# A change to a kernel

A Trainium2 kernel in raw Bass for eight cores. Each change is traced through the code before it is run; then its result is given, and at the end why.

## The inputs

From the reference program:

~~~python
kernel_name = 'mk_seq_postln_d1_jaxref_2048_bd54ba'
def setup_inputs(seed: int = 0):
    np.random.seed(seed)
    _w = jnp.asarray
    def _L0_attn_setup():
        import jax, jax.numpy as jnp
        import numpy as np
        B, T, D = (4, 2048, 2048)
        HS, NH, NG = (128, 16, 4)
        R = NH // NG
        key = jax.random.key(seed)
        ks = jax.random.split(key, 8)
        s = 0.02
        return {'x': jax.random.normal(ks[0], (B, T, D), dtype=jnp.float32), 'WQ': jax.random.normal(ks[1], (HS * NH, D), dtype=jnp.float32) * s, 'bQ': jax.random.normal(ks[2], (HS * NH,), dtype=jnp.float32) * s, 'WK': jax.random.normal(ks[3], (HS * NG, D), dtype=jnp.float32) * s, 'bK': jax.random.normal(ks[4], (HS * NG,), dtype=jnp.float32) * s, 'WV': jax.random.normal(ks[5], (HS * NG, D), dtype=jnp.float32) * s, 'bV': jax.random.normal(ks[6], (HS * NG,), dtype=jnp.float32) * s, 'proj': jax.random.normal(ks[7], (HS * NH, D), dtype=jnp.float32) * s}
    _L0_attn_in = _L0_attn_setup()
    def _L0_ffn_setup():
        import jax, jax.numpy as jnp
        import numpy as np
        HIDDEN = 2048
        INTER = 5632
        B, S = (2, 2048)
        def _ternary(key, shape):
            return jax.random.randint(key, shape, -1, 2).astype(jnp.float32)
        key = jax.random.key(seed)
        ks = jax.random.split(key, 7)
        x = jax.random.normal(ks[0], (B, S, HIDDEN), dtype=jnp.float32)
        gate_w = _ternary(ks[1], (INTER, HIDDEN))
        up_w = _ternary(ks[2], (INTER, HIDDEN))
        down_w = _ternary(ks[3], (HIDDEN, INTER))
        gate_s = jax.random.uniform(ks[4], (INTER,), minval=0.01, maxval=0.1, dtype=jnp.float32)
        up_s = jax.random.uniform(ks[5], (INTER,), minval=0.01, maxval=0.1, dtype=jnp.float32)
        down_s = jax.random.uniform(ks[6], (HIDDEN,), minval=0.01, maxval=0.1, dtype=jnp.float32)
        return {'x': x, 'gate_w': gate_w, 'up_w': up_w, 'down_w': down_w, 'gate_s': gate_s, 'up_s': up_s, 'down_s': down_s}
    _L0_ffn_in = _L0_ffn_setup()
    _d = {
        "L0_attn_x": _L0_attn_in["x"],
        "L0_attn_WQ": _L0_attn_in["WQ"],
        "L0_attn_bQ": _L0_attn_in["bQ"],
        "L0_attn_WK": _L0_attn_in["WK"],
        "L0_attn_bK": _L0_attn_in["bK"],
        "L0_attn_WV": _L0_attn_in["WV"],
        "L0_attn_bV": _L0_attn_in["bV"],
        "L0_attn_proj": _L0_attn_in["proj"],
        "L0_ffn_gate_w": _L0_ffn_in["gate_w"],
        "L0_ffn_up_w": _L0_ffn_in["up_w"],
        "L0_ffn_down_w": _L0_ffn_in["down_w"],
        "L0_ffn_gate_s": _L0_ffn_in["gate_s"],
        "L0_ffn_up_s": _L0_ffn_in["up_s"],
        "L0_ffn_down_s": _L0_ffn_in["down_s"],
    }
    _x0 = _d["L0_attn_x"]
    _d["L0_attn_x"] = jax.random.normal(jax.random.fold_in(jax.random.key(seed), 1), (2, 4096, 2048), dtype=_x0.dtype)
    del _x0
    return _d
~~~

## The kernel

This version passes the check below. Parts that the changes do not touch are left out, as marked.

~~~python
import math
import numpy as np
import ml_dtypes
import concourse.bass as bass
import concourse.mybir as mybir
from concourse.bass_utils import run_bass_kernel_spmd
F32 = mybir.dt.float32
BF16 = mybir.dt.bfloat16
AF = mybir.ActivationFunctionType
OP = mybir.AluOpType
AX = mybir.AxisListType
D = 2048
CT = 16
DQ = 512
T = 4096
NQ = 1024
NT = 8
IT = 44
HI = 6
# ... lines 20 to 24 left out
class Prog:
# ... lines 26 to 36 left out
    def op(self, eng, fn, waits=(), inc=True):
        name = self.sem(self.own[eng]) if inc else None
        self.q[eng].append((fn, [w for w in waits if w is not None], name, 1))
# ... lines 40 to 43 left out
    def pe(self, fn, waits=(), inc=False):
        return self.op("tensor", fn, waits, inc)
    def ve(self, fn, waits=(), inc=True):
        return self.op("vector", fn, waits, inc)
    def se(self, fn, waits=(), inc=True):
        return self.op("scalar", fn, waits, inc)
    def dma(self, eng, fn, sem, waits=()):
        name = self.sem(sem)
        self.q[eng].append((fn, [w for w in waits if w is not None], name, 16))
        self.cnt[name] += 16
        return (name, self.cnt[name])
    def wait(self, eng, waits):
        self.q[eng].append((None, [w for w in waits if w is not None], None, 0))
    def emit(self):
        with self.nc.Block() as blk:
            for eng, items in self.q.items():
                def body(e, items=items):
                    seen = {}
                    for fn, waits, name, k in items:
                        for s, v in waits:
# ... lines 64 to 73 left out
def build_program():
# ... lines 75 to 77 left out
    xT = din("xT", [NT, 128, CT, 512])
# ... lines 79 to 81 left out
    wvd = din("wvd", [128, CT, DQ])
# ... lines 83 to 90 left out
    gsd = din("gsd", [128, IT])
    usd = din("usd", [128, IT])
    dsd = din("dsd", [1, D])
    mskd = din("mskd", [128, 512], BF16)
    idbd = din("idbd", [128, 128], BF16)
    outd = nc.dram_tensor("outd", [NQ, D], F32, kind="ExternalOutput").ap()
    x1fd = nc.dram_tensor("x1fd", [NQ, D], F32, kind="Internal").ap()
    out_r = outd.rearrange("(q p) o -> q p o", p=128)
    x1f_r = x1fd.rearrange("(q p) o -> q p o", p=128)
    x1f_c = x1fd.rearrange("(q p) o -> p q o", p=128)
    def sb(name, shape, dt, kb):
        return nc.alloc_sbuf_tensor_at(name, [128] + shape, dt, offset=BASE + int(kb * KB))
    kT = [sb("kT%d" % j, [4, 512], BF16, 80 + 8 * j) for j in range(HI)]
    vv = [sb("vv%d" % j, [4, 512], BF16, kb) for j, kb in enumerate((84, 92, 100, 108, 116, 124, 16, 20))]
    wkn = sb("wkn", [4, D], BF16, 0)
    qw = sb("qw", [CT, 256], BF16, 24)
    wk = sb("wk", [CT, DQ], BF16, 0)
    wv = sb("wv", [CT, DQ], BF16, 64)
# ... lines 109 to 115 stand in the diff
    qn = sb("qn", [DQ], BF16, 205)
    LSC = sb("lsc", [4, 512], F32, 24)
    LPP = [sb("lpp0", [4, 512], BF16, 184), sb("lpp1", [3, 512], BF16, 188)]
    LZN = sb("lzn", [512], BF16, 191)
    USC = sb("usc_", [8, 512], F32, 152)
    UPP = sb("upp", [8, 512], BF16, 184)
    UZN = sb("uzn", [512], BF16, 78)
    x1b = sb("x1b", [D], BF16, 74)
    y1 = [sb("y1%d" % i, [D], F32, kb) for i, kb in enumerate((168, 176, 152, 160))]
    pt = [sb("pt%d" % i, [4, 128], BF16, 192 + i) for i in range(4)]
    zT = [sb("zT%d" % i, [4, 128], BF16, 196 + i) for i in range(4)]
    x1T = [sb("x1T0", [CT, 512], BF16, 0), sb("x1T1", [CT, 512], BF16, 16)]
    gu = [sb("gu%d" % i, [2, CT, 128], BF16, 32 + 8 * i) for i in range(4)]
    hT = [sb("hT0", [IT, 512], BF16, 64), sb("hT1", [IT, 512], BF16, 108)]
    dT = [sb("dT%d" % i, [4, 512], BF16, 152 + 4 * i) for i in range(8)]
    sil = [sb("sil%d" % i, [512], F32, 200 + 2 * i) for i in range(2)]
    y2 = sb("y2", [NT, D], F32, 0)
    x1r = sb("x1r", [NT, 512], F32, 184)
    dsb = [sb("dsb0", [512], F32, 200), sb("dsb1", [512], F32, 202)]
    bvb = sb("bvb", [DQ], F32, 200)
    bqb = sb("bqb", [DQ], F32, 202)
    msk = sb("msk", [512], BF16, 204)
    o = 206.0
    def small(name, shape, dt=F32, size=4):
        nonlocal o
        t = sb(name, shape, dt, o)
        o += -(-math.prod(shape) * size // 32) * 32 / KB
        return t
    gsc = small("gsc", [IT])
    usc = small("usc", [IT])
    bkc = small("bkc", [4])
    bkh = small("bkh", [4, 2], BF16, 2)
# ... lines 148 to 151 left out
    mx = small("mx", [2, 8])
    nmx = small("nmx", [NT])
    sm = small("sm", [NT, 2])
    rec = small("rec", [NT])
    st = small("st", [2, 4, 6])
    mv = small("mv", [2, 2])
# ... lines 158 to 164 stand in the diff
    bank = [nc.alloc_psum_tensor("pb%d" % i, [128, 512], F32) for i in range(8)]
    bankb = [b[:].bitcast(BF16) for b in bank]
    P = Prog(nc)
    bf = [None] * 8
    t_wk, t_wv = [None] * CT, [None] * CT
    t_x = [[None] * CT for _ in range(NT)]
    def load_piece(dst, src, lo, hi, sem, table, waits=()):
        tk = P.dma("gpsimd", lambda e: e.dma_start(out=dst[:, lo:hi, :], in_=src[:, lo:hi, :]),
                   sem, waits)
        for ct in range(lo, hi):
# ... lines 175 to 188 stand in the diff
    const("bkc", bkc[:], bkd)
    const("bvb", bvb[:], bvr.broadcast_to([128, DQ]), [t_x[0][4]])
    const("bqr", stg[0][:], bqr.unsqueeze(0).broadcast_to([128, 4, DQ]), [t_x[1][15]])
    for nm, dst, src in (("bq16", bq16[:], bqd), ("idb", idb[:], idbd), ("msk", msk[:], mskd),
                         ("gsc", gsc[:], gsd), ("usc", usc[:], usd)):
        const(nm, dst, src)
# ... lines 195 to 198 left out
    def stage(src, table, i, dst, b, gate=None):
        tl = P.dma("sync", lambda e: e.dma_start(out=stg[b][:], in_=src), "stg%d" % b,
                   [t_stg[b], gate])
        fold_q.append((b, tl, table, i, dst))
    def fold():
        b, tl, table, i, dst = fold_q.pop(0)
        t1 = P.ve(lambda e: e.tensor_add(stg[b][:, 0:2, :], stg[b][:, 0:2, :], stg[b][:, 2:4, :]),
                  [tl])
        t_stg[b] = table[i] = P.ve(
# ... lines 208 to 210 left out
    def stage_wq(b, gate=None):
        nonlocal n_wq
        i = n_wq
        n_wq += 1
        stage(wqd[i], t_wq, i, wqs[:, i, :], b, gate)
# ... lines 216 to 221 left out
    def folds_wq(n):
        for _ in range(n):
            b = fold()
            if n_wq < CT:
                stage_wq(b)
            else:
                stage_pj(b)
    def folds_pj(n):
        for _ in range(n):
            b = fold()
            if n_pj < 16 and b < 2:
                stage_pj(b)
    t_kT = [[None] * 4 for _ in range(NT)]
    t_vv = [None] * 32
    t_own = [None] * 6
    t_qT = [None] * NT
    t_kv = [None] * NT
    def evac_k(j, dq, bk, tm):
        t_kT[j][dq] = bf[bk] = P.se(lambda e: e.activation(
            out=kT[j][:, dq, :], in_=bank[bk][:], func=AF.Identity,
            bias=bkc[:, dq:dq + 1]), [tm, t_c["bkc"]])
    def evac_v(j, sv, bk, tm):
        t_vv[j * 4 + sv] = bf[bk] = P.ve(lambda e: e.tensor_add(
# ... lines 245 to 255 stand in the diff
            tm = mm_k(j, dq, ct, bk, [t_x[j][ct], bf[bk] if ct == 0 else None], ct == CT - 1)
        evac_k(j, dq, bk, tm)
    def v_group(j, sv, bk):
        for ct in range(CT):
# ... lines 260 to 290 stand in the diff
                tm = P.pe(lambda e, ct=ct, dq=dq: e.matmul(
                    bank[dq][:], wqs[:, ct, dq * 128:(dq + 1) * 128], xown[:, ct, :],
                    start=(ct == 0), stop=(ct == CT - 1)),
                    [t_wq[ct], t_own[3], bf[dq]] if ct == 0 else [t_wq[ct]], ct == CT - 1)
                if ct == CT - 1:
                    t_qT[0] = bf[dq] = P.se(lambda e, dq=dq: e.activation(
                        out=qT[:, dq, 0:512], in_=bank[dq][:], func=AF.Identity,
                        bias=bqc[:, dq:dq + 1]), [tm, t_bqc])
        for i in range(1, 4):
            t_qT[i] = t_qT[0]
    t_qn = [None] * NT
# ... lines 302 to 308 stand in the diff
                start=(ct == 0), stop=(ct == CT - 1)),
                [bf[bk], t_wq[CT - 1], t_own[5]] if ct == 0 else (), ct == CT - 1)
        if i > 5:
            t_kv[i] = tm
        t_qn[i] = bf[bk] = P.ve(lambda e: e.tensor_add(qn[:], bank[bk][:], bqb[:]),
                                [tm, t_bqb, t_qn_free])
    def q_turn(i, bk):
        nonlocal t_qn_free
        for dq in range(4):
            tm = P.pe(lambda e, dq=dq: e.transpose(
                bankb[bk][:, dq * 128:(dq + 1) * 128], qn[:, dq * 128:(dq + 1) * 128],
                idb[:]), [bf[bk], t_qn[i], t_c["idb"]] if dq == 0 else (), dq == 3)
        t_qn_free = tm
# ... lines 322 to 343 stand in the diff
            t_bqc = P.ve(lambda e: e.tensor_reduce(bqc[:], bq16[:], axis=AX.X, op=OP.add),
                         [t_c["bq16"]])
            t_bqb = t_stg[0] = P.ve(
                lambda e: e.tensor_add(bqb[:], stg[0][:, 0, :], stg[0][:, 1, :]), [t])
            stage_wq(0)
        if j < 5:
            folds_wq([0, 3, 4, 4, 5][j])
        if j == 5:
            load_x(6, [t_kv[4], t_own[4], t_wq[14]])
            load_x(7, [t_kv[5], t_own[5]])
            t_wkn = [P.dma("gpsimd", lambda e, h=h: e.dma_start(
# ... lines 355 to 359 left out
    place = {i: m for m, i in enumerate(order)}
# ... lines 361 to 364 left out
    t_zn_free = None
    t_pt = [None] * 4
    t_zT = [None] * 4
    t_zTr = [None] * NT
    t_exp = [None] * NT
# ... lines 370 to 380 stand in the diff
                    bank[6][:, 2 * (i - HI):2 * (i - HI) + 2], qT[:, g, i * 128:(i + 1) * 128],
                    bkh[:, g, :], start=(g == 0), stop=(g == 3)),
                    [bf[6], t_bkh, t_qT[6], t_qT[7]] if i == 6 and g == 0 else (), i == 7 and g == 3)
        t_qb = bf[6] = P.ve(lambda e: e.tensor_reduce(
            qb[:], bank[6][:, 0:4].rearrange("p (i h) -> p i h", i=2), axis=AX.X, op=OP.add), [tm])
        for h in range(8):
            bk = (0, 1, 7)[h % 3]
            for d in (2 * h, 2 * h + 1):
                for g in range(4):
                    tm = P.pe(lambda e, d=d, g=g, bk=bk: e.matmul(
                        bank[bk][:, (d % 2) * 256:(d % 2 + 1) * 256],
                        wkn[:, g, d * 128:(d + 1) * 128], qT[:, g, HI * 128:NQ],
                        start=(g == 0), stop=(g == 3)),
                        [bf[bk], *t_wkn, t_qT[6], t_qT[7]] if d % 2 == 0 and g == 0 else (),
                        d % 2 == 1 and g == 3)
            dst = qw[:, 2 * h:2 * h + 2, :].rearrange("p d t -> p (d t)")
            if h % 2 == 0:
                t_a = bf[bk] = P.se(lambda e, dst=dst, bk=bk: e.activation(
                    out=dst, in_=bank[bk][:], func=AF.Copy), [tm, t_sc["l"]])
            else:
                t_b = bf[bk] = P.ve(lambda e, dst=dst, bk=bk: e.tensor_copy(dst, bank[bk][:]),
                                    [tm, t_sc["l"]])
        t_qw = t_a
        t_qw2.append(t_b)
    t_z = [None] * NT
    t_zn = [None] * NT
    t_x1b = [None] * NT
    t_xb_free = None
    t_st1 = [None] * NT
# ... lines 410 to 415 stand in the diff
    def sc_of(i):
        return (USC, "u") if i > 3 else (LSC, "l")
    def pp_of(i):
        return (UPP, "u") if i > 3 else (LPP[(3 - i) % 2], (3 - i) % 2)
    buf1 = [0, 1, 0, 1, 0, 1, 2, 3]
    def load_xq(m):
        i, b = order[m], buf1[m]
        w = [t_st1[order[m - 2]], t_x1b[order[m - 2]]] if 2 <= m < 6 else ([t_stg[b]] if m < 2 else [t_exp[4][-1]])
        t_xq[i] = P.dma("sync", lambda e: e.dma_start(out=y1[b][:], in_=xq[i]), "xq%d" % b,
                        [t for t in w if t is not None])
    def scores(i):
# ... lines 427 to 433 stand in the diff
                for dq in range(4):
                    tm = P.pe(lambda e, c=c, dq=dq, bk=bk: e.matmul(
                        bank[bk][:], qT[:, dq, i * 128:(i + 1) * 128], kT[c][:, dq, :],
                        start=(dq == 0), stop=(dq == 3 and c < i)),
                        [bf[bk], t_qT[i], t_kT[c][3]] if dq == 0 else (), dq == 3 and c < i)
# ... lines 439 to 445 stand in the diff
                tm = P.pe(lambda e, bk=bk: e.matmul(
                    bank[bk][:], idb[:], msk[:], start=False, stop=True), [t_c["msk"], t_c["idb"]], True)
            tv = bf[bk] = P.ve(lambda e, c=c, bk=bk: e.tensor_scalar(
                out=buf[:, i - c, :], in0=bank[bk][:],
                scalar1=qb[:, i - HI:i - HI + 1] if c >= HI else 0.0, scalar2=None,
                op0=OP.add, op1=OP.max, accum_out=mx[:, b, c:c + 1]),
                [tm, t_sc.get(key), t_qb if c >= HI else None])
        tn = P.ve(lambda e: e.tensor_reduce(
            nmx[:, i:i + 1], mx[:, b, 0:i + 1], axis=AX.X, op=OP.max, negate=True), [tv])
        t_nm[i] = tn
        t_last_sc[i] = tm
    def softmax(i):
        buf, key = sc_of(i)
        pb, pkey = pp_of(i)
        tn = t_nm[i]
        n = i + 1
        cuts = [(0, (n + 1) // 2, 0), ((n + 1) // 2, n, 1)] if n > 2 else [(0, n, 0)]
        te = []
        for lo, hi, h in cuts:
            te.append(P.se(lambda e, lo=lo, hi=hi, h=h: e.activation(
                out=pb[:, lo:hi, :], in_=buf[:, lo:hi, :], func=AF.Exp,
                bias=nmx[:, i:i + 1], scale=1.0, accum_out=sm[:, i, h:h + 1]), [tn, t_pp.get(pkey)]))
        t_sc[key] = te[-1]
        t_exp[i] = [te[0] if p < cuts[0][1] else te[-1] for p in range(n)]
    def turn_p(i, c):
        nonlocal nt, npt
        pb, pkey = pp_of(i)
        bk = T_BANKS[nt % len(T_BANKS)]
        nt += 1
        r = npt % 4
        npt += 1
        for j in range(4):
            tm = P.pe(lambda e, j=j: e.transpose(
                bankb[bk][:, j * 128:(j + 1) * 128], pb[:, i - c, j * 128:(j + 1) * 128], idb[:]),
                [bf[bk], t_exp[i][i - c]] if j == 0 else (), j == 3)
        t_pp[pkey] = tm
        tv = bf[bk] = P.se(lambda e: e.activation(
# ... lines 483 to 494 stand in the diff
                r, tv = ready[m - 2]
                for j in range(4):
                    first, last = m == 2 and j == 0, m == len(cs) + 1 and j == 3
                    tm = P.pe(lambda e, c=c, r=r, j=j, first=first, last=last: e.matmul(
                        bank[Z_BANK][:], pt[r][:, j, :], vv[c][:, j, :],
                        start=first, stop=last),
                        [tv, t_vv[c * 4 + 3], bf[Z_BANK] if first else None] if j == 0 else (), j == 3)
                t_pt[r] = tm
            if m in hooks:
                hooks[m]()
        t_z[i] = tm
        zn = UZN if i > 3 else LZN
        t_zn[i] = bf[Z_BANK] = P.ve(lambda e: e.tensor_copy(zn[:], bank[Z_BANK][:]),
                                    [tm, t_zn_free])
# ... lines 509 to 511 left out
        bk = T_BANKS[nt % len(T_BANKS)]
# ... lines 513 to 520 left out
    def reciprocal(i):
        if i > 1:
            t1 = P.ve(lambda e: e.tensor_scalar(
                out=rec[:, i:i + 1], in0=sm[:, i, 0:1], scalar1=sm[:, i, 1:2], scalar2=RSQ,
                op0=OP.add, op1=OP.mult), [t_exp[i][-1]])
        else:
            t1 = P.ve(lambda e: e.tensor_scalar(
                out=rec[:, i:i + 1], in0=sm[:, i, 0:1], scalar1=RSQ, scalar2=None,
                op0=OP.mult), [t_exp[i][-1]])
        t_rec[i] = P.ve(lambda e: e.reciprocal(rec[:, i:i + 1], rec[:, i:i + 1]), [t1])
    def project(i, c, pb):
        b, h = buf1[place[i]], place[i] % 2
        if c == 0:
            reciprocal(i)
        for d in range(4):
            tm = P.pe(lambda e, d=d: e.matmul(
                bank[pb][:], zT[i % 4][:, d, :], pjs[:, d, c * 512:(c + 1) * 512],
                start=(d == 0), stop=(d == 3)),
                [bf[pb], t_zTr[i], t_pj[4 * c + 3]] if d == 0 else (), d == 3)
        ty = bf[pb] = P.ve(lambda e: e.scalar_tensor_tensor(
# ... lines 541 to 550 stand in the diff
                out=ve_[:, h:h + 1], in0=mv[:, h, 1:2], scalar1=float(EPS), scalar2=None, op0=OP.add),
                [t1])
    def norm_a(i):
        b, h = buf1[place[i]], place[i] % 2
        t1 = P.se(lambda e: e.activation(out=lnv[:, h:h + 1], in_=ve_[:, h:h + 1], func=AF.Ln), [t_stat[i]])
        t1 = P.se(lambda e: e.activation(out=rstd[:, h:h + 1], in_=lnv[:, h:h + 1], func=AF.Exp,
                                         scale=-0.5), [t1])
        t_n[i] = P.ve(lambda e: e.tensor_scalar(
            out=y1[b][:], in0=y1[b][:], scalar1=mv[:, h, 0:1], scalar2=rstd[:, h:h + 1],
            op0=OP.subtract, op1=OP.mult), [t1])
        t_st1[i] = P.dma("sync", lambda e: e.dma_start(out=x1f_r[i], in_=y1[b][:]), "x1f%d" % b, [t_n[i]])
    def norm_b(i):
        m, b = place[i], buf1[place[i]]
        t_x1b[i] = P.se(lambda e: e.activation(out=x1b[:], in_=y1[b][:], func=AF.Copy),
                        [t_n[i], t_xb_free])
        if m + 2 < 6:
            load_xq(m + 2)
    def turn_x1(i):
        nonlocal nt, t_xb_free
        for h in range(2):
            bk = T_BANKS[nt % len(T_BANKS)]
            nt += 1
            for d in range(8):
                tm = P.pe(lambda e, d=d, h=h, bk=bk: e.transpose(
                    bankb[bk][:, d * 128:(d + 1) * 128],
                    x1b[:, (h * 8 + d) * 128:(h * 8 + d + 1) * 128], idb[:]),
                    [bf[bk], t_x1b[i]] if d == 0 else (), d == 7)
            src = bankb[bk].rearrange("p (d t) -> p d t", d=8)
            dst = x1T[i // 4][:, h * 8:h * 8 + 8, (i % 4) * 128:(i % 4 + 1) * 128]
            if h == 0:
                ta = bf[bk] = P.se(lambda e, dst=dst, src=src: e.activation(
                    out=dst, in_=src, func=AF.Copy), [tm])
            else:
                tb = bf[bk] = P.ve(lambda e, dst=dst, src=src: e.tensor_copy(dst, src), [tm])
        t_xb_free = tm
        t_x1T[i] = [ta, tb]
# ... lines 587 to 591 left out
    t_h = [[None, None] for _ in range(IT)]
    nu = 0
    def load_gu(it, waits=()):
        nonlocal ngu
        s = ngu % 4
        ngu += 1
        gu_at[it] = (s, P.dma("gpsimd", lambda e: e.dma_start(out=gu[s][:], in_=gud[it]),
                              "gu%d" % s, list(waits) + [t_gu_free[s]]))
    def half(it, tch, w, bk, more=()):
        s, tg = gu_at[it]
        xw = [t for i in range(4 * tch, 4 * tch + 4) for t in t_x1T[i]]
        for ct in range(CT):
            tm = P.pe(lambda e, ct=ct: e.matmul(
                bank[bk][:], gu[s][:, w, ct, :], x1T[tch][:, ct, :],
                start=(ct == 0), stop=(ct == CT - 1)),
                [tg, bf[bk]] + xw if ct == 0 else (), ct == CT - 1)
        t_gu_free[s] = tm
        return tm
    def unit(it, tch, gb, ub, more=(), between=()):
        nonlocal nu
        s = nu % 2
        nu += 1
        tm = half(it, tch, 0, gb)
        ta = bf[gb] = P.se(lambda e: e.activation(
            out=sil[s][:], in_=bank[gb][:], func=AF.Silu, scale=gsc[:, it:it + 1]),
            [tm, t_sil[s], t_c["gsc"], *more])
        for fn in between:
            fn()
        tm = half(it, tch, 1, ub)
# ... lines 621 to 634 stand in the diff
    scores(2)
    softmax(2)
    folds_pj(1)
    q_turn(4, 5)
# ... lines 639 to 644 stand in the diff
    scores(1)
    softmax(1)
    folds_pj(1)
# ... lines 648 to 653 stand in the diff
    values(1)
    q_tile(7, 1)
    folds_pj(1)
    scores(0)
    softmax(0)
    folds_pj(1)
    turn_z(1)
# ... lines 661 to 666 stand in the diff
    v_group(7, 3, 0)
    turn_z(0)
    query_keys()
    folds_pj(2)
    load_xq(0)
    load_xq(1)
    FIRST = 6
    u_more = [t_vv[31], t_qn[7]]
    def part(i, c, pb):
        return lambda: project(i, c, pb)
    prev = None
    for i, lo in ((7, 3), (6, 2), (5, 1), (4, 0)):
        scores(i)
        if i == 6:
            for it in range(4):
                load_gu(it, [t_last_sc[6]] if it == 0 else ())
        if prev is not None:
            turn_x1(lo + 1)
        softmax(i)
        if prev is not None:
            turn_z(prev)
# ... lines 688 to 694 stand in the diff
    load_xq(7)
    T_BANKS.remove(7)
    project(7, 0, 0)
    project(7, 1, 1)
# ... lines 699 to 721 stand in the diff
    att_end = [w for i in range(NT) for w in t_x1T[i]] + [t_st1[i] for i in (7, 6, 5, 4)]
    ring = [0, 1, 2, 3, 4, 5, 6, 7]
    nr = 0
    seq = [(2, 1), (3, 1), (4, 1), (5, 1)]
    again = [0, 1]
    for it in range(FIRST, IT):
        seq += [(it, 1), (it, 0)]
        if it in (12, 20):
            seq.append(((it - 12) // 8, 1))
    loads = [s[0] for n, s in enumerate(seq) if n >= 4 and s[1] == 1]
    t_dT = [None] * 44
    t_dT_free = [None] * 44
    def load_dT(s, waits):
        t_dT[s] = P.dma("gpsimd", lambda e: e.dma_start(out=dT[s % 8][:], in_=dnd[s // 11, s % 11]),
                        "dT%d" % (s % 8), waits)
    left = {}
    for it, h in seq:
        left[it] = left.get(it, 0) + 1
    for n, (it, h) in enumerate(seq):
        unit(it, h, ring[nr % 8], ring[(nr + 1) % 8], att_end if n == 0 else ())
        nr += 2
        left[it] -= 1
        if left[it] == 0 and loads:
            load_gu(loads.pop(0))
        if (it, h) == (16, 0):
            for s in range(8):
                load_dT(s, att_end)
    t_ds = [None] * 4
    t_add = [None] * NT
    t_x1r = None
    t_out = []
    gate_end = [t_h[IT - 1][0], t_h[IT - 1][1]]
    def down(ch):
        nonlocal t_x1r
        t_ds[ch] = P.dma("sync", lambda e, ch=ch: e.dma_start(
            out=dsb[ch % 2][:], in_=dsd[:, ch * 512:(ch + 1) * 512].broadcast_to([128, 512])),
            "ds%d" % (ch % 2), [t_add[NT - 1]] if ch >= 2 else gate_end)
# ... lines 759 to 769 stand in the diff
            s = ch * 11 + it // 4
            for tt in range(NT):
                hw = t_h[IT - 5] if it == 0 else (t_h[IT - 1] if it == IT - 4 else [])
                tm = mm(tt, it, [t_dT[s], bf[tt] if it == 0 else None, *hw], it % 4 == 3 and tt == NT - 1)
            if it % 4 == 3:
                t_dT_free[s] = tm
                if s + 8 < 44:
# ... lines 777 to 797 stand in the diff
                t1 = P.se(lambda e, tt=tt: e.activation(
# ... lines 799 to 814 stand in the diff
            if s + 8 < 44:
                load_dT(s + 8, [tm])
        if ch < 3:
            for tt in range(NT):
                t_add[tt] = P.ve(lambda e, tt=tt: e.tensor_add(
                    y2[:, tt, ch * 512:(ch + 1) * 512], y2[:, tt, ch * 512:(ch + 1) * 512],
                    x1r[:, tt, :]), [t_st[tt], t_x1r])
                P.ve(lambda e, tt=tt: e.bn_stats(
# ... lines 823 to 829 stand in the diff
    b, cc = c // 4, c % 4
    return b, (np.arange(NT)[:, None] * 512 + cc * 128 + np.arange(128)[None, :]).reshape(-1)
def kernel(L0_attn_x, L0_attn_WQ, L0_attn_bQ, L0_attn_WK, L0_attn_bK,
           L0_attn_WV, L0_attn_bV, L0_attn_proj, L0_ffn_gate_w, L0_ffn_up_w,
           L0_ffn_down_w, L0_ffn_gate_s, L0_ffn_up_s, L0_ffn_down_s):
# ... lines 835 to 842 left out
    wvd = con(WV.reshape(DQ, CT, 128).transpose(2, 1, 0))
    wknd = con(WK.reshape(4, 128, D).transpose(1, 0, 2))
    wqd = con(WQ.reshape(4, DQ, CT, 128).transpose(2, 3, 0, 1))
    prd = con(proj.reshape(4, 4, 128, 4, 512).transpose(1, 3, 2, 0, 4))
    g4 = arr(L0_ffn_gate_w).reshape(IT, 128, CT, 128).transpose(0, 3, 2, 1)
    u4 = arr(L0_ffn_up_w).reshape(IT, 128, CT, 128).transpose(0, 3, 2, 1)
# ... lines 849 to 871 left out
        in_maps.append(dict(shared, xT=xTc, xq=con(x[b][own].reshape(NT, 128, D)), mskd=con(m)))
# ... lines 873 to 879 left out
~~~

## The check

Each version is built for the chip and then run in the instruction-level simulator with its race detector on. The run must end, and the outputs must be finite and agree with the reference within bounds. A version can fail by a data race, a semaphore race, a deadlock, NaN or inf, wrong values, a read of memory that it has not written, or a refusal by the build. The simulator fills memory that was never written with NaN and refuses most reads of bytes that still belong to an earlier tile.

## Change 1, to the kernel above

~~~diff
--- before.py
+++ after.py
@@ -109,7 +109,8 @@
     wqs = sb("wqs", [CT, DQ], BF16, 152)
     xown = sb("xown", [CT, 512], BF16, 16)
     xown4 = [sb("xown4", [CT, 128], BF16, 192), sb("xown5", [CT, 128], BF16, 196)]
-    xch = [sb("xch0", [CT, 512], BF16, 32), sb("xch1", [CT, 512], BF16, 48)]
+    xch = [sb("xch%d" % i, [CT, 512], BF16, kb) for i, kb in enumerate((32, 48, 128))]
+    XB = [0, 1, 2, 1, 0, 1, 0, 1]
     stg = [sb("stg%d" % i, [4, 512], F32, 168 + 8 * i) for i in range(3)]
     pjs = sb("pjs", [4, D], BF16, 128)
     qT = sb("qT", [4, NQ], BF16, 144)
@@ -158,7 +159,7 @@
     ve_ = small("vpe", [2])
     lnv = small("lnv", [2])
     rstd = small("rstd", [2])
-    st2 = sb("st2", [NT, 4, 6], F32, 204)
+    st2 = sb("st2", [NT, 5, 6], F32, 204)
     mv2 = sb("mv2", [NT, 2], F32, 205)
     lv2 = sb("lv2", [NT, 3], F32, 205.25)
     assert o <= 207.8
@@ -175,14 +176,16 @@
             table[ct] = tk
     def load_x(j, waits):
         for p in range(4):
-            load_piece(xch[j % 2], xT[j], 4 * p, 4 * p + 4, "x%d_%d" % (j % 2, p), t_x[j],
+            load_piece(xch[XB[j]], xT[j], 4 * p, 4 * p + 4, "x%d_%d" % (XB[j], p), t_x[j],
                        waits if p == 0 else ())
     cuts0 = [0, 2, 4, 8, 12, 14, 16]
     for p, (lo, hi) in enumerate(zip(cuts0, cuts0[1:])):
         load_piece(wk, wkd, lo, hi, "wk%d" % p, t_wk)
         load_piece(xch[0], xT[0], lo, hi, "xa%d" % p, t_x[0])
-        load_piece(wv, wvd, lo, hi, "wv%d" % p, t_wv)
-    load_x(1, [t_wk[14]])
+    load_x(1, [t_wk[8]])
+    for p in range(4):
+        load_piece(wv, wvd, 4 * p, 4 * p + 4, "wv%d" % p, t_wv, [t_x[0][15]])
+    load_x(2, [t_wv[7]])
     t_c = {}
     def const(nm, dst, src, waits=()):
         t_c[nm] = P.dma("sync", lambda e: e.dma_start(out=dst, in_=src), "c_" + nm, waits)
@@ -245,11 +248,11 @@
             vv[j][:, sv, :], bank[bk][:], bvb[:]), [tm, t_c["bvb"]])
     def mm_k(j, dq, ct, bk, waits, inc):
         return P.pe(lambda e: e.matmul(
-            bank[bk][:], wk[:, ct, dq * 128:(dq + 1) * 128], xch[j % 2][:, ct, :],
+            bank[bk][:], wk[:, ct, dq * 128:(dq + 1) * 128], xch[XB[j]][:, ct, :],
             start=(ct == 0), stop=(ct == CT - 1)), waits, inc)
     def mm_v(j, sv, ct, bk, waits, inc):
         return P.pe(lambda e: e.matmul(
-            bank[bk][:], xch[j % 2][:, ct, sv * 128:(sv + 1) * 128], wv[:, ct, :],
+            bank[bk][:], xch[XB[j]][:, ct, sv * 128:(sv + 1) * 128], wv[:, ct, :],
             start=(ct == 0), stop=(ct == CT - 1)), waits, inc)
     def k_group(j, dq, bk):
         for ct in range(CT):
@@ -260,31 +263,27 @@
             tm = mm_v(j, sv, ct, bk, [t_wv[ct], t_x[j][ct], bf[bk] if ct == 0 else None], ct == CT - 1)
         evac_v(j, sv, bk, tm)
         t_kv[j] = tm
-    def k_outer(j):
-        for lo in range(0, CT, 4):
-            for dq in range(4):
-                for ct in range(lo, lo + 4):
-                    tm = mm_k(j, dq, ct, dq, [t_x[j][ct], bf[dq] if ct == 0 else None], ct == CT - 1)
-                if lo + 4 == CT:
-                    evac_k(j, dq, dq, tm)
     def own_copy(j):
         dst = xown[:, :, j * 128:(j + 1) * 128] if j < 4 else xown4[j - 4][:]
-        t_own[j] = P.ve(lambda e: e.tensor_copy(dst, xch[j % 2][:, :, 0:128]),
+        t_own[j] = P.ve(lambda e: e.tensor_copy(dst, xch[XB[j]][:, :, 0:128]),
                         [t_x[j][ct] for ct in range(CT)])
-    def kv_first():
-        for lo, hi in zip(cuts0, cuts0[1:]):
+    def k_outer(j, cuts, b0):
+        for lo, hi in zip(cuts, cuts[1:]):
             for dq in range(4):
                 for ct in range(lo, hi):
-                    tm = mm_k(0, dq, ct, dq, [t_wk[ct], t_x[0][ct]], ct == CT - 1)
+                    tm = mm_k(j, dq, ct, b0 + dq, [t_wk[ct], t_x[j][ct]], ct == CT - 1)
                 if hi == CT:
-                    evac_k(0, dq, dq, tm)
+                    evac_k(j, dq, b0 + dq, tm)
+    def v_outer(j, b0):
+        for lo in range(0, CT, 4):
             for sv in range(4):
-                for ct in range(lo, hi):
-                    tm = mm_v(0, sv, ct, 4 + sv, [t_wv[ct]], ct == CT - 1)
-                if hi == CT:
-                    evac_v(0, sv, 4 + sv, tm)
-        t_kv[0] = tm
-        own_copy(0)
+                for ct in range(lo, lo + 4):
+                    tm = mm_v(j, sv, ct, b0 + sv, [t_wv[ct], bf[b0 + sv] if ct == 0 else None],
+                              ct == CT - 1)
+                if lo + 4 == CT:
+                    evac_v(j, sv, b0 + sv, tm)
+        t_kv[j] = tm
+        own_copy(j)
     def q_batch():
         for ct in range(CT):
             for dq in range(4):
@@ -302,7 +301,7 @@
     t_qn_free = None
     t_bqb = None
     def q_tile(i, bk):
-        src = xown4[i - 4][:] if i < 6 else xch[i % 2][:, :, 0:128]
+        src = xown4[i - 4][:] if i < 6 else xch[XB[i]][:, :, 0:128]
         for ct in range(CT):
             tm = P.pe(lambda e, ct=ct: e.matmul(
                 bank[bk][:], src[:, ct, :], wqs[:, ct, :],
@@ -322,22 +321,26 @@
         t_qT[i] = bf[bk] = P.se(lambda e: e.activation(
             out=qT[:, :, i * 128:(i + 1) * 128],
             in_=bankb[bk][:, 0:512].rearrange("p (d t) -> p d t", d=4), func=AF.Copy), [tm])
-    kv_first()
-    stage_wq(1, t_x[1][15])
+    k_outer(0, cuts0, 0)
+    k_outer(1, [0, 4, 8, 12, 16], 4)
+    v_outer(0, 0)
+    stage_wq(1, t_wv[15])
     stage_wq(2)
     t_wkn = None
     for j in range(1, HI):
-        if j < 5:
-            load_x(j + 1, [t_kv[j - 1], t_own[j - 1]])
-        if j == 1:
-            k_outer(j)
-        else:
+        if 1 < j < 5:
+            u = (None, None, 1, 0, 3)[j]
+            load_x(j + 1, [t_kv[u], t_own[u]])
+        if j > 1:
             for dq in range(4):
                 k_group(j, dq, dq)
         tk = t_kT[j][3]
-        for sv in range(4):
-            v_group(j, sv, 4 + sv)
-        own_copy(j)
+        if j == 1:
+            v_outer(1, 4)
+        else:
+            for sv in range(4):
+                v_group(j, sv, 4 + sv)
+            own_copy(j)
         if j == 1:
             t = P.ve(lambda e: e.tensor_add(stg[0][:, 0:2, :], stg[0][:, 0:2, :], stg[0][:, 2:4, :]),
                      [t_c["bqr"]])
@@ -370,11 +373,11 @@
     t_nm = [None] * NT
     t_last_sc = [None] * NT
     t_qw = t_qb = None
+    t1 = P.ve(lambda e: e.tensor_copy(bkh[:, :, 0], bkc[:]), [t_c["bkc"]])
+    t_bkh = P.ve(lambda e: e.tensor_sub(bkh[:, :, 1], bkc[:], bkh[:, :, 0]), [t1])
     t_qw2 = []
     def query_keys():
         nonlocal t_qw, t_qb
-        t1 = P.ve(lambda e: e.tensor_copy(bkh[:, :, 0], bkc[:]), [t_c["bkc"]])
-        t_bkh = P.ve(lambda e: e.tensor_sub(bkh[:, :, 1], bkc[:], bkh[:, :, 0]), [t1])
         for i in (6, 7):
             for g in range(4):
                 tm = P.pe(lambda e, i=i, g=g: e.matmul(
@@ -410,6 +413,7 @@
     t_xq = [None] * NT
     t_x1T = [None] * NT
     t_stat = [None] * NT
+    t_y = [[None] * 4 for _ in range(NT)]
     t_rec = [None] * NT
     t_norm = [None] * NT
     t_n = [None] * NT
@@ -427,7 +431,7 @@
         nonlocal ns
         b = place[i] % 2
         buf, key = sc_of(i)
-        for c in range(i, -1, -1):
+        for c in [c for c in range(i, -1, -1) if c < HI] + [c for c in range(i, -1, -1) if c >= HI]:
             bk = S_BANKS[ns % 2]
             ns += 1
             if c < HI:
@@ -439,7 +443,7 @@
             else:
                 for ct in range(CT):
                     tm = P.pe(lambda e, c=c, ct=ct, bk=bk: e.matmul(
-                        bank[bk][:], qw[:, ct, (i - HI) * 128:(i - HI + 1) * 128], xch[c % 2][:, ct, :],
+                        bank[bk][:], qw[:, ct, (i - HI) * 128:(i - HI + 1) * 128], xch[XB[c]][:, ct, :],
                         start=(ct == 0), stop=(ct == CT - 1 and c < i)),
                         [bf[bk], t_qw, *t_qw2, t_x[c][15]] if ct == 0 else (), ct == CT - 1 and c < i)
             if c == i:
@@ -483,12 +487,15 @@
             out=pt[r][:].rearrange("p j t -> p (j t)"), in_=bankb[bk][:, 0:512], func=AF.Copy),
             [tm, t_pt[r]])
         return r, tv
+    turned = {}
+    def turn_ahead(i):
+        turned[i] = [turn_p(i, c) for c in range(i, max(i - 3, -1), -1)]
     def values(i, hooks=None):
         hooks = hooks or {}
         cs = list(range(i, -1, -1))
-        ready = {}
+        ready = dict(enumerate(turned.get(i, [])))
         for m in range(len(cs) + 2):
-            if m < len(cs):
+            if m < len(cs) and m not in ready:
                 ready[m] = turn_p(i, cs[m])
             if m >= 2:
                 c = cs[m - 2]
@@ -541,10 +548,14 @@
             out=y1[b][:, c * 512:(c + 1) * 512], in0=bank[pb][:], scalar=rec[:, i:i + 1],
             in1=y1[b][:, c * 512:(c + 1) * 512], op0=OP.mult, op1=OP.add),
             [tm, t_rec[i], t_xq[i]])
-        ts = P.ve(lambda e: e.bn_stats(out=st[:, h, c, :], in_=y1[b][:, c * 512:(c + 1) * 512]),
-                  [ty])
         t_zT[i % 4] = tm
-        if c == 3:
+        t_y[i][c] = ty
+    def stats(i, cols):
+        b, h = buf1[place[i]], place[i] % 2
+        for c in cols:
+            ts = P.ve(lambda e, c=c: e.bn_stats(out=st[:, h, c, :], in_=y1[b][:, c * 512:(c + 1) * 512]),
+                      [t_y[i][c]])
+        if cols[-1] == 3:
             t1 = P.ve(lambda e: e.bn_aggr(out=mv[:, h, :], in_=st[:, h].rearrange("p a s -> p (a s)")),
                       [ts])
             t_stat[i] = P.ve(lambda e: e.tensor_scalar(
@@ -621,14 +632,15 @@
         t_h[it][tch] = bf[ub] = t_sil[s] = P.ve(lambda e: e.scalar_tensor_tensor(
             out=hT[tch][:, it, :], in0=bank[ub][:], scalar=usc[:, it:it + 1],
             in1=sil[s][:], op0=OP.mult, op1=OP.mult), [tm, ta, t_c["usc"], *more])
+    folds_pj(1)
     v_group(6, 0, 0)
     q_turn(5, 5)
-    folds_pj(1)
     scores(3)
     softmax(3)
     folds_pj(1)
     q_tile(4, 1)
     folds_pj(1)
+    turn_ahead(3)
     v_group(6, 1, 0)
     folds_pj(1)
     values(3)
@@ -639,6 +651,7 @@
     v_group(6, 2, 1)
     folds_pj(1)
     turn_z(3)
+    turn_ahead(2)
     v_group(6, 3, 0)
     folds_pj(1)
     values(2)
@@ -648,6 +661,7 @@
     q_tile(6, 1)
     folds_pj(1)
     turn_z(2)
+    turn_ahead(1)
     v_group(7, 0, 0)
     folds_pj(1)
     q_turn(6, 5)
@@ -661,6 +675,7 @@
     v_group(7, 1, 0)
     folds_pj(1)
     q_turn(7, 5)
+    turn_ahead(0)
     v_group(7, 2, 1)
     folds_pj(1)
     values(0)
@@ -688,7 +703,8 @@
         project(lo, 0, 0)
         project(lo, 1, 1)
         project(lo, 2, 0)
-        values(i, {1: part(lo, 3, 1), i - 1: lambda lo=lo: norm_a(lo),
+        stats(lo, (0, 1, 2))
+        values(i, {1: lambda lo=lo: (project(lo, 3, 1), stats(lo, (3,))), i - 1: lambda lo=lo: norm_a(lo),
                    i + 1: lambda lo=lo: norm_b(lo)})
         prev = i
     load_xq(6)
@@ -699,23 +715,20 @@
     turn_x1(0)
     project(7, 2, 7)
     project(7, 3, 6)
+    stats(7, (0, 1, 2, 3))
     turn_z(4)
     unit(0, 0, 0, 1, u_more, [lambda: norm_a(7)])
     norm_b(7)
     load_gu(4)
-    project(6, 0, 7)
-    project(6, 1, 6)
-    unit(1, 0, 0, 1, u_more, [part(6, 2, 7), part(6, 3, 6), lambda: turn_x1(7), lambda: norm_a(6)])
-    norm_b(6)
-    load_gu(5)
-    project(5, 0, 7)
-    project(5, 1, 6)
-    unit(2, 0, 0, 1, u_more, [part(5, 2, 7), part(5, 3, 6), lambda: turn_x1(6), lambda: norm_a(5)])
-    norm_b(5)
-    project(4, 0, 7)
-    project(4, 1, 6)
-    unit(3, 0, 0, 1, u_more, [part(4, 2, 7), part(4, 3, 6), lambda: turn_x1(5), lambda: norm_a(4)])
-    norm_b(4)
+    for n, i in ((1, 6), (2, 5), (3, 4)):
+        project(i, 0, 7)
+        project(i, 1, 6)
+        unit(n, 0, 0, 1, u_more, [lambda: stats(i, (0, 1)), part(i, 2, 7), part(i, 3, 6),
+                                  lambda: stats(i, (2, 3)), lambda: turn_x1(i + 1),
+                                  lambda: norm_a(i)])
+        norm_b(i)
+        if n == 1:
+            load_gu(5)
     unit(4, 0, 0, 1, u_more)
     turn_x1(4)
     unit(5, 0, 0, 1, u_more)
@@ -759,11 +772,11 @@
         t_x1r = P.dma("sync", lambda e, ch=ch: e.dma_start(
             out=x1r[:], in_=x1f_c[:, :, ch * 512:(ch + 1) * 512]), "x1r",
             [t_st1[i] for i in range(NT)] + (gate_end if ch == 0 else [t_add[NT - 1]]))
-        def mm(tt, it, waits, inc):
+        def mm(tt, it, waits, inc, lo=0, hi=512):
             s = ch * 11 + it // 4
             return P.pe(lambda e: e.matmul(
-                bank[tt][:], hT[tt // 4][:, it, (tt % 4) * 128:(tt % 4 + 1) * 128], dT[s % 8][:, it % 4, :],
-                start=(it == 0), stop=(it == IT - 1)), waits, inc)
+                bank[tt][:, lo:hi], hT[tt // 4][:, it, (tt % 4) * 128:(tt % 4 + 1) * 128], dT[s % 8][:, it % 4, lo:hi],
+                start=(it == 0), stop=(it == IT - 1 and hi == 512)), waits, inc)
         cut = 40 if ch < 3 else 16
         tm = None
         for it in range(cut):
@@ -777,21 +790,26 @@
                     load_dT(s + 8, [tm])
         t_st = [None] * NT
         for tt in range(NT):
-            for it in range(cut, IT):
-                s = ch * 11 + it // 4
-                hw = t_h[IT - 1] if it == IT - 4 else []
-                tm = mm(tt, it, [t_dT[s], *hw] if it % 4 == 0 else (), it == IT - 1)
-            t_st[tt] = bf[tt] = P.ve(lambda e, tt=tt: e.scalar_tensor_tensor(
-                out=y2[:, tt, ch * 512:(ch + 1) * 512], in0=bank[tt][:], scalar=1.0,
-                in1=dsb[ch % 2][:], op0=OP.mult, op1=OP.mult), [tm, t_ds[ch], *(gate_end if ch == 0 else ())])
+            parts = [(0, 384), (384, 512)] if ch == 3 and tt == NT - 1 else [(0, 512)]
+            for lo, hi in parts:
+                for it in range(cut, IT):
+                    s = ch * 11 + it // 4
+                    hw = t_h[IT - 1] if it == IT - 4 else []
+                    tm = mm(tt, it, [t_dT[s], *hw] if it % 4 == 0 else (), it == IT - 1, lo, hi)
+                c0, c1 = ch * 512 + lo, ch * 512 + hi
+                t_st[tt] = P.ve(lambda e, tt=tt, lo=lo, hi=hi, c0=c0, c1=c1: e.scalar_tensor_tensor(
+                    out=y2[:, tt, c0:c1], in0=bank[tt][:, lo:hi], scalar=1.0,
+                    in1=dsb[ch % 2][:, lo:hi], op0=OP.mult, op1=OP.mult),
+                    [tm, t_ds[ch], *(gate_end if ch == 0 else ())])
+                if ch == 3:
+                    ta = P.ve(lambda e, tt=tt, lo=lo, hi=hi, c0=c0, c1=c1: e.tensor_add(
+                        y2[:, tt, c0:c1], y2[:, tt, c0:c1], x1r[:, tt, lo:hi]), [t_st[tt], t_x1r])
+                    tb = P.ve(lambda e, tt=tt, lo=lo, c0=c0, c1=c1: e.bn_stats(
+                        out=st2[:, tt, 4 if lo else ch, :], in_=y2[:, tt, c0:c1]), [ta])
+            bf[tt] = t_st[tt]
             if ch == 3:
-                ta = P.ve(lambda e, tt=tt: e.tensor_add(
-                    y2[:, tt, ch * 512:(ch + 1) * 512], y2[:, tt, ch * 512:(ch + 1) * 512],
-                    x1r[:, tt, :]), [t_st[tt], t_x1r])
-                tb = P.ve(lambda e, tt=tt: e.bn_stats(
-                    out=st2[:, tt, ch, :], in_=y2[:, tt, ch * 512:(ch + 1) * 512]), [ta])
-                t1 = P.ve(lambda e, tt=tt: e.bn_aggr(
-                    out=mv2[:, tt, :], in_=st2[:, tt].rearrange("p a s -> p (a s)")), [tb])
+                t1 = P.ve(lambda e, tt=tt, n=3 + len(parts): e.bn_aggr(
+                    out=mv2[:, tt, :], in_=st2[:, tt, 0:n, :].rearrange("p a s -> p (a s)")), [tb])
                 t1 = P.ve(lambda e, tt=tt: e.tensor_scalar(
                     out=lv2[:, tt, 0:1], in0=mv2[:, tt, 1:2], scalar1=float(EPS), scalar2=None,
                     op0=OP.add), [t1])
@@ -799,16 +817,28 @@
                     out=lv2[:, tt, 1:2], in_=lv2[:, tt, 0:1], func=AF.Ln), [t1])
                 t1 = P.se(lambda e, tt=tt: e.activation(
                     out=lv2[:, tt, 2:3], in_=lv2[:, tt, 1:2], func=AF.Exp, scale=-0.5), [t1])
-                npart = 4 if tt == NT - 1 else 1
-                w = D // npart
-                for q in range(npart):
-                    tn = P.ve(lambda e, tt=tt, q=q, w=w: e.tensor_scalar(
-                        out=y2[:, tt, q * w:(q + 1) * w], in0=y2[:, tt, q * w:(q + 1) * w],
-                        scalar1=mv2[:, tt, 0:1], scalar2=lv2[:, tt, 2:3],
-                        op0=OP.subtract, op1=OP.mult), [t1])
-                    t_out.append(P.dma("sync", lambda e, tt=tt, q=q, w=w: e.dma_start(
-                        out=out_r[tt][:, q * w:(q + 1) * w], in_=y2[:, tt, q * w:(q + 1) * w]),
-                        "out", [tn]))
+                if tt < NT - 1:
+                    pieces = [(0, D, "vector")]
+                else:
+                    pieces = [(1280, 1664, "scalar"), (0, 640, "vector"), (1664, D, "scalar"),
+                              (640, 1280, "vector")]
+                    tb = P.ve(lambda e, tt=tt: e.tensor_scalar(
+                        out=lv2[:, tt, 0:1], in0=mv2[:, tt, 0:1], scalar1=lv2[:, tt, 2:3],
+                        scalar2=-1.0, op0=OP.mult, op1=OP.mult), [t1])
+                for c0, c1, eng in pieces:
+                    if eng == "vector":
+                        tn = P.ve(lambda e, tt=tt, c0=c0, c1=c1: e.tensor_scalar(
+                            out=y2[:, tt, c0:c1], in0=y2[:, tt, c0:c1],
+                            scalar1=mv2[:, tt, 0:1], scalar2=lv2[:, tt, 2:3],
+                            op0=OP.subtract, op1=OP.mult), [t1])
+                    else:
+                        tn = P.se(lambda e, tt=tt, c0=c0, c1=c1: e.activation(
+                            out=y2[:, tt, c0:c1], in_=y2[:, tt, c0:c1], func=AF.Identity,
+                            scale=lv2[:, tt, 2:3], bias=lv2[:, tt, 0:1]), [tb])
+                    t_out.append(P.dma("sync" if eng == "vector" else "scalar",
+                                       lambda e, tt=tt, c0=c0, c1=c1: e.dma_start(
+                                           out=out_r[tt][:, c0:c1], in_=y2[:, tt, c0:c1]),
+                                       "out" if eng == "vector" else "outs", [tn]))
         s0 = ch * 11 + cut // 4
         for s in range(s0, ch * 11 + 11):
             t_dT_free[s] = tm
@@ -823,7 +853,7 @@
                     out=st2[:, tt, ch, :], in_=y2[:, tt, ch * 512:(ch + 1) * 512]), [t_add[tt]])
     for ch in range(4):
         down(ch)
-    P.wait("sync", [t_out[-1]])
+    P.wait("sync", [t_out[-1], t_out[-2]])
     P.emit()
     return nc
 def rows(c):
~~~

### Trace

1. The diff, hunk by hunk.
- `xch` gains `xch2` at KiB 128; `XB = [0, 1, 2, 1, 0, 1, 0, 1]` maps chunks to buffers in `load_x`, `mm_k`, `mm_v`, `own_copy`, `q_tile`, `scores`.
- `st2` grows to [8, 5, 6] f32.
- Loads: `wv` in four pieces gated on `t_x[0][15]`; `load_x(1, [t_wk[8]])`; `load_x(2, [t_wv[7]])`; semaphores `x2_p`.
- `kv_first` is replaced by `k_outer(0)` on banks 0-3, `k_outer(1)` on 4-7, `v_outer(0, 0)`, `v_outer(1, 4)`; new reload gates `u`.
- The `bkh` ops move earlier; `scores` takes c < 6 first.
- `turn_ahead` pre-transposes up to three `pt` slots.
- `bn_stats` and `bn_aggr` move into `stats`; `folds_pj(1)` moves up.
- `down`: for ch 3, tt 7, bank 7 splits into columns 0:384 and 384:512; normalisation splits over VectorE and ScalarE; semaphore `outs`; a new final wait.

2. Space. `xch2` holds 16·512·2 = 16 KiB, KiB 128-144, and ends where `qT` starts. It overlaps `pjs` (128-144) and `vv[5]` (124-128) only touches its edge. `st2` takes 8·5·6·4 = 960 bytes from KiB 204 and ends 64 bytes below `mv2` at 205.

3. Can a `pjs` fold overwrite chunk 2 while it is read? `folds_wq` counts 3, 4, 4, 5 give 16 folds for j = 1..4, all of `wq`; the first `pjs` write is the `folds_pj(1)` after the j loop. On VectorE it follows `evac_v` for chunks 3-5, each waiting on a PE `tm` that comes after chunk 2's matmuls. The Trainium skill, "TensorE: Matmul & The Clock Gate", states that matmuls complete in program order. `own_copy(2)` is an earlier read on the same engine, and the fold's write of `pjs` waits for VectorE's own later count `t1`. So chunk 2 is finished by then.

4. Buffer reloads. j=2: `load_x(3, [t_kv[1], t_own[1]])`, XB[3]=1, last held chunk 1. j=3: `load_x(4)` into buffer 0 waits on chunk 0. j=4: `load_x(5)` into buffer 1 waits on chunk 3. j=5: chunk 6 into buffer 0 waits `t_kv[4]`, chunk 7 into buffer 1 waits `t_kv[5]`. Each token is set before use, since `v_outer` and `v_group` set `t_kv`. Every reload names the previous tenant.

5. Opening matmuls. `k_outer` has no `bf` wait, but banks 0-3 and 4-7 are first used there. `v_outer(0, 0)` waits `bf[b0 + sv]` at ct 0, the `evac_k` token. It omits `t_x`, but the earlier `mm_k` waited on `t_x[j][ct]` on the same queue. Load gates: `t_wk[8]` is piece (8,12), `t_x[0][15]` and `t_wv[7]` are DMAs already issued on GpSimd, so no cycle forms.

6. `bkh` is a `small` tensor with its own bytes; `query_keys` reads `t_bkh` from the enclosing scope. In `scores(7)` the order becomes 5..0, then 7, 6; `tn` waits on the last `tv`, and all `mx` columns are written earlier on VectorE. The mask matmul stays with `c == i`.

7. `turn_ahead(3)` turns c = 3, 2, 1 into three consecutive `pt` slots; `values(3)` turns c = 0 at m=3 into the fourth. Each turn after the first four waits `t_pt[r]`, set by an earlier `values` or earlier in the same one, ahead of it in program order. Bank use is guarded by `bf[bk]`. `ready` keys 0, 1, 2 match `cs[0..2]`. Whether `softmax(1)` and `softmax(0)` precede their `turn_ahead`: both are printed before. No slot is reused unread.

8. `stats`. Each `bn_stats` waits `t_y[i][c]`; `bn_aggr` waits the last `ts`, behind the earlier ones on VectorE. The lambdas capturing `i` in the loop over (6, 5, 4) run inside `unit` during the same trip. `stats(i, (2, 3))` precedes `norm_a(i)`, so `t_stat[i]` exists. With `h = place[i] % 2`, the previous `bn_aggr` on the same `st[:, h]` lies two tiles back.

9. `down(3)`, accumulation in bank 7. `cut = 16`. For it 0..15 the full-width matmuls run with `start` at it 0, setting the written-bits on columns 0:512. Part (0,384) adds it 16..43 without `start`; part (384,512) does the same on its columns. No second `start` clears the bits, so the sums are right.

10. `down(3)`, tt 7: who touches bank 7, and when? After part 1's last matmul (`it == IT - 1`, incrementing), VectorE runs `scalar_tensor_tensor(... in0=bank[tt][:, lo:hi] ...)` on columns 0:384, waiting `[tm, t_ds[ch]]`. TensorE goes straight on to part 2: `mm(tt, it, [t_dT[s], *hw] if it % 4 == 0 else (), ...)` writing `bank[7][:, 384:512]`. Does anything hold these behind the read? `t_dT[s]` for s = 37..43 was met in part 1; `hw` is `t_h[43]`, met long before. `bf[tt] = t_st[tt]` is set only after both parts, and these matmuls do not wait on `bf` anyway. So 28 matmuls of N=128 write bank 7 on all 128 partitions while VectorE reads the same bank, started by the same increment. The Trainium skill, "PSUM — Partial Sum Buffer", states that a TensorE write and a VectorE read on one bank and quadrant collide even at disjoint columns, and that PSUM is to be guarded by bank. This pair is unordered on every schedule: a PSUM bank conflict.

11. Statistics for tt 7. Entry 3 gets columns 1536:1920, entry 4 (`4 if lo else ch`) gets 1920:2048; `bn_aggr` reads n = 5 entries, all written; other tiles read n = 4. The Trainium skill does not say how `bn_aggr` combines unequal counts; any error would show only in the output comparison, after step 10.

12. Final pieces. `lv2[:, 7, 0:1]` is overwritten with −mean·rstd after `t1`, the Exp that waited on the Ln reading that element. ScalarE computes x·rstd + bias on 1280:1664 and 1664:2048; VectorE covers 0:640 and 640:1280, disjoint. The ScalarE ops wait `tb`, which follows `ta`. `t_out[-1]` is the last `out` count (9 DMAs, 144) and `t_out[-2]` the last `outs` count (32); both are full totals, so neither wait can be met early.

13. Weighing. Steps 2-9 and 12 close on printed waits. Step 11 is at most a possible value error, seen only at the end. Step 10 is an unordered TensorE write and VectorE read of bank 7, present on every schedule and met during the run. The version is forecast to fail there as a data race of the PSUM bank-conflict kind.

Verdict before the run: it fails with a data race (chance of passing: 14 in 100).

### Result

The version failed with a data race.

~~~text
PsumBankConflict: PSUM bank conflict (core 0): DVE READ(pb7) and the earlier PE WRITE(pb7) both use PSUM bank 7, partitions 0-31, and nothing orders them: the earlier instruction is PE instruction #6117 and engine DVE is only synchronized with PE instructions through #6100.
Prior Instruction I-7693 :  PE Matmult out=[dt.float32@pb7_set+384:[[512, 128], [1, 128]]] in=[dt.bfloat16@dT1_103_set+384:[[2048, 128], [1, 128]], dt.bfloat16@hT1_101_set+16768:[[22528, 128], [1, 128]]] start_tensor_calc=False stop_tensor_calc=False tile_size=(128, 128) tile_position=(0, 0) 
Current Instruction I-8799 : DVE TensorScalarPtr out=[dt.float32@y2_112_set+15872:[[16384, 128], [1, 384]]] in=[dt.float32@pb7_set:[[512, 128], [1, 384]], 1, dt.float32@dsb1_115_set:[[512, 128], [1, 384]]] op0=AluOpType.mult reverse0=False op1=AluOpType.mult reverse1=False apply_transpose=False is_tensor_scalar_addr=False is_scalar_tensor_tensor=True is_tensor_tensor_scan=False negate_second_output=False  update:S[ve]++1
~~~

## Trying a fix

Step 10 found this fault. The message's #6100 is part 1's last matmul (it 43); #6117, column 384, slot dT1, hT1 offset 16768, is part 2's matmul at it 32. A repair must hold part 2's matmuls until part 1's VectorE read completes.

~~~diff
--- before.py
+++ after.py
@@ -796,5 +796,5 @@
                     s = ch * 11 + it // 4
                     hw = t_h[IT - 1] if it == IT - 4 else []
-                    tm = mm(tt, it, [t_dT[s], *hw] if it % 4 == 0 else (), it == IT - 1, lo, hi)
+                    tm = mm(tt, it, [t_dT[s], *hw, t_st[tt]] if it % 4 == 0 else (), it == IT - 1, lo, hi)
                 c0, c1 = ch * 512 + lo, ch * 512 + hi
                 t_st[tt] = P.ve(lambda e, tt=tt, lo=lo, hi=hi, c0=c0, c1=c1: e.scalar_tensor_tensor(
~~~

`t_st[tt]` is None in the first part, so that wait is dropped; in part 2 it holds the read's count, met at it 16 before any write. Of TensorE's work the read needs only part 1's `tm`, so no cycle forms. Part 1's add and statistics still overlap part 2. The remaining risks were hidden behind this stop: `bn_aggr` over unequal counts, and a read of columns whose last matmul lacks `stop`. Both weigh less than the closed fault. Chance of passing: 83 in 100.

The patched version stopped with an error in the simulator.

~~~text
RuntimeError: Attempt to read from psum tensor pb7 but that data is in the middle of an accumulation group. 
~~~

### A second try, on top of the first

The first fault is gone, but the first try fell short: ordering the read did not make it legal. The new message says that data in pb7 was read in the middle of an accumulation group; it gives no instruction or columns. In `down(3)` at tt 7, `start` at it 0 opens the group over columns 0:512. Part 1 ends it 43 with hi 384, so `stop=(it == IT - 1 and hi == 512)` is false, and VectorE then reads columns 0:384. The split accumulation set this off. A repair must close the group over every column before any read. Stopping in each part would have part 2 continue without `start` in a bank already stopped once. Full-width matmuls close it once; evacuation and statistics stay split.

~~~diff
--- before.py
+++ after.py
@@ -792,9 +792,9 @@
         for tt in range(NT):
             parts = [(0, 384), (384, 512)] if ch == 3 and tt == NT - 1 else [(0, 512)]
+            for it in range(cut, IT):
+                s = ch * 11 + it // 4
+                hw = t_h[IT - 1] if it == IT - 4 else []
+                tm = mm(tt, it, [t_dT[s], *hw] if it % 4 == 0 else (), it == IT - 1)
             for lo, hi in parts:
-                for it in range(cut, IT):
-                    s = ch * 11 + it // 4
-                    hw = t_h[IT - 1] if it == IT - 4 else []
-                    tm = mm(tt, it, [t_dT[s], *hw, t_st[tt]] if it % 4 == 0 else (), it == IT - 1, lo, hi)
                 c0, c1 = ch * 512 + lo, ch * 512 + hi
                 t_st[tt] = P.ve(lambda e, tt=tt, lo=lo, hi=hi, c0=c0, c1=c1: e.scalar_tensor_tensor(
~~~

With the defaults 0:512, the matmul at it 43 carries `stop` over the whole bank and increments; both VectorE reads wait for that `tm`, and no TensorE write to bank 7 follows. Both faults therefore close. The price is the overlap of matmuls with evacuation in the last tile; its split pieces remain. The main risk left is `bn_aggr` over entries of 384 and 128 columns, visible only in the output comparison, with the ScalarE pieces a smaller one. Chance of passing: 86 in 100.

The patched version passed the check.

The pass confirms that both PSUM faults are cured in the simulator, nothing having run on a chip. It gives up the overlap of part 2's matmuls with part 1's evacuation; split evacuation stays. The first try's "must hold part 2's matmuls" is false: here the read waits instead. The second's "over every column before any read" was not shown. The first try had listed the read without `stop` among the risks that weigh less, yet that read stopped its run.

## Why change 1 failed

Two engines may not use one bank and quadrant together, even on disjoint columns: the rule comes from the PSUM page that step 10 names, and the first message repeats it. In the original kernel VectorE's read followed the whole 512-column group, and the next writer waited on `bf[tt]`.

The first try's run adds a second rule, the simulator's: data may not be read while its accumulation group is open. Order alone does not close a group; `stop` does, and the original gave it at `it == IT - 1`, full width, before each read. The change withheld it from part 1 through `hi == 512`.

A chip would be harmed by the first fault: that page reports a collision error and mostly wrong data for the reader (chip not run). By the same page `stop` has no observable effect there, and hardware allows a synchronised read inside a group.

The trace in hindsight. The forecast was right, and step 10 decided it; its s = 37..43 recounts, but "started by the same increment" fits only the read, since part 2 simply follows in TensorE's queue. Step 9 holds for the sums, yet it passed over part 1's missing `stop`, the second fault, so step 13 closed it too early. Step 11's doubt about `bn_aggr` over entries of 384 and 128 columns is settled only as far as the simulator and the check's bounds reach: the patched version keeps five entries with those widths, and its outputs agree within the bounds. It leaves the code of steps 2-8 and 12 untouched and passes. Step 3 rested on the left-out end of `fold` and on `stage_pj`; step 8's "two tiles back" rested on the left-out `order`.

To carry over. When a change splits one PSUM bank's accumulation into column parts so that the first part is evacuated early, check whether that read and the later part's matmuls are ordered, one way or the other, or use different banks, and, for the simulator, whether the group has had its `stop` before the read; disjoint columns of one bank and quadrant still collide.
